# A change to a kernel

A Trainium2 kernel in raw Bass. Each change is traced through the code before it is run; then its result is given, and at the end why.

## The inputs

From the reference program:

~~~python
kernel_name = 'mk_seq_postln_d1_jaxref_r8_4b2c8f'
~~~

The reference program's inputs, by name, type and shape:

~~~text
L0_attn_hidden: float32 [4, 1024, 128]
L0_attn_norm1_w: float32 [128]
L0_attn_norm2_w: float32 [128]
L0_attn_g_wq: float32 [128, 128]
L0_attn_g_kv_down: float32 [128, 32]
L0_attn_g_k_up: float32 [32, 32]
L0_attn_g_v_up: float32 [32, 32]
L0_attn_g_wo: float32 [128, 128]
L0_attn_l_wq: float32 [128, 128]
L0_attn_l_wk: float32 [128, 32]
L0_attn_l_wv: float32 [128, 32]
L0_attn_l_wo: float32 [128, 128]
L0_ffn_sg_w: float32 [256, 128]
L0_ffn_su_w: float32 [256, 128]
L0_ffn_sd_w: float32 [128, 256]
L0_ffn_router_w: float32 [8, 128]
L0_ffn_routing_bias: float32 [8]
L0_ffn_wg: float32 [8, 256, 128]
L0_ffn_wu: float32 [8, 256, 128]
L0_ffn_wd: float32 [8, 128, 256]
~~~

## The kernel

This version passes the check below. Parts that the changes do not touch are left out, as marked.

~~~python
from contextlib import ExitStack
import concourse.bass as bass
from concourse import mybir
F32 = mybir.dt.float32
U32 = mybir.dt.uint32
BF16 = mybir.dt.bfloat16
ALU = mybir.AluOpType
ACT = mybir.ActivationFunctionType
AX = mybir.AxisListType
P = 128
D = 128
HEADS, GROUPS, HD = 16, 4, 8
REP = HEADS // GROUPS
B, S = 4, 1024
TPB = S // P
TILES = B * TPB
WINDOW = 32
CT = 4
CN = CT * P
CHUNKS = TILES // CT
QK = (HEADS + GROUPS) * HD
KV = GROUPS * HD
PROJ = QK + KV
PARTS = 3
ROWS = PARTS * PARTS * HD
KPAD = 96
VW = 32
EXPERTS, FF = 8, 256
# ... lines 29 to 32 left out
BANK = 512
# ... lines 34 to 36 left out
def pair_count(c, par):
    return (c - par) * 8 + (AHEAD + 1) * 16
def prime(engine, semaphore, per):
    engine.nop().then_inc(semaphore, AHEAD * per)
def nth(steps, name):
    return steps.index(name) + 1
BATCH_CHUNKS = TPB // CT
PREPARE = [(0, "square"), (1, "sum"), (2, "invert"), (3, "refine"), (4, "scale", 0), (6, "scale", 1),
           (5, "turn_tokens", 0), (6, "move_tokens", 0), (7, "turn_tokens", 1), (8, "move_tokens", 1),
           (9, "project", 0, 0), (10, "rotate", 0, 0), (11, "project", 0, 1), (12, "rotate", 0, 1),
           (13, "project", 1, 0), (14, "rotate", 1, 0), (15, "project", 1, 1), (16, "rotate", 1, 1)]
PREPARE += [(13, "add", 0), (14, "square_heads", 0), (15, "sum_heads", 0), (16, "invert_heads", 0),
            (17, "normalise", 0), (18, "part1", 0), (19, "rest", 0), (20, "part23", 0),
            (18, "add", 1), (19, "square_heads", 1), (20, "sum_heads", 1), (21, "invert_heads", 1),
            (22, "normalise", 1), (24, "part1", 1), (25, "rest", 1), (26, "part23", 1),
            (21, "turn_parts", 0, 0), (22, "move_parts", 0, 0), (23, "turn_parts", 0, 1), (24, "move_parts", 0, 1),
            (27, "turn_parts", 1, 0), (28, "move_parts", 1, 0), (29, "turn_parts", 1, 1), (30, "move_parts", 1, 1),
# ... lines 54 to 60 left out
PV_LAG = 3
LAYERS = 2
RUNS = LAYERS * B
def slots_of_run(run):
    slots = []
    if run >= B:
        for qt in range(TPB):
            slots.append([("full", run, qt, qt, g, g * BANK) for g in range(3)])
            last = [("full", run, qt, qt, 3, 0)]
            if qt:
                last.append(("corner", run, qt, qt - 1, None, BANK))
            slots.append(last)
        return slots
    for qt in range(TPB):
        for kt in [qt] + list(range(qt)):
            for first in range(0, GROUPS, RING_BANKS):
                slots.append([("full", run, qt, kt, first + k, k * BANK) for k in range(RING_BANKS)])
    return slots
STACK_DMAS = 2 * PARTS * PARTS
def attention_layers(nc, st):
    x, ident, ident_bf, eps, q_dram, k_dram = (
        st[k] for k in ("x", "ident", "ident_bf", "rms_eps", "q_dram", "k_dram"))
    slots, first_slot = [], []
    for run in range(RUNS):
        first_slot.append(len(slots))
        slots += slots_of_run(run)
    first_slot.append(len(slots))
    N = len(slots)
    QTILES = RUNS * TPB
    q_of = lambda it: it[1] * TPB + it[2]
    last_of = {}
    for n, items in enumerate(slots):
        for it in items:
            last_of[q_of(it)] = n
    L1 = first_slot[B]
    score_bank = [n % RING_SLOTS * RING_BANKS if n < L1 else TILE_SLOTS[(n - L1) % 2] for n in range(N)]
    prob_bank = [n % PROB_SLOTS * RING_BANKS if n < L1 else TILE_PROBS[(n - L1) % 4] for n in range(N)]
    banks_of = [-(-(slots[n][-1][-1] + 1) // BANK) for n in range(N)]
    def last_before(bank):
        def overlap(m, n):
            return bank[m] < bank[n] + banks_of[n] and bank[n] < bank[m] + banks_of[m]
        return [max((m for m in range(max(n - 2 * PROB_SLOTS, 0), n) if overlap(m, n)), default=None)
                for n in range(N)]
    score_before, prob_before = last_before(score_bank), last_before(prob_bank)
    order = [q_of(it) for items in slots for it in items]
    weighed_upto = [sum(len(items) for items in slots[:n + 1]) for n in range(N)]
    tile_weighed = [len(order) - order[::-1].index(q) for q in range(QTILES)]
    run_weighed = [weighed_upto[first_slot[run + 1] - 1] for run in range(RUNS)]
    pool_masks, dve_masks, pool_upto, dve_upto = {}, {}, [], []
    for n, items in enumerate(slots):
        diagonal = [it for it in items if it[0] == "full" and it[2] == it[3]]
        if n >= L1 and (n - L1) % 2:
            pool_masks[n] = items
        elif diagonal:
# ... lines 115 to 143 stand in the diff
    SUM, SPLITS = 6, 3
    def layer(run):
        return run // B
    with ExitStack() as ctx:
        def sb(name, shape, dt=F32):
            return ctx.enter_context(nc.sbuf_tensor(name, shape, dt))
        def ps(name, shape, dt=F32):
            return ctx.enter_context(nc.psum_tensor(name, shape, dt))
        def sem(name):
            return ctx.enter_context(nc.semaphore(name))
        def two(name, shape, dt=F32):
            return [sb(f"{name}{p}", shape, dt) for p in range(2)]
        qs, ks, va, vc = (st[k] for k in ("qs", "ks", "va", "vc"))
        v_all = sb("v_all", [P, TILES, KV])
        prob = sb("prob", [P, PROB_BANKS * BANK])
        sums = sb("sums", [P, REP, P])
        rden = sb("rden", [P, REP, GROUPS])
        on = sb("on", [P, GROUPS, REP, HD])
# ... lines 162 to 183 stand in the diff
        squares = sb("squares", [P, 2 * CT * QK])
        sqh = [squares[:, c * CT * QK:(c + 1) * CT * QK] for c in range(2)]
        sq = squares[:, 0:TPB * D].rearrange("p (t d) -> p t d", d=D)
        hs, hi, head_spare = (sb(n, [P, CT * QK // HD]) for n in ("hs", "hi", "head_spare"))
        part = [sb(f"part{i}", [P, CT * QK], BF16) for i in range(PARTS)]
        zq, zk = two("zq", [P, PARTS, CN], BF16), sb("zk", [PARTS * KV, CN], BF16)
        masks_made, values, rows_cleared = sem("masks_made"), sem("values"), sem("rows_cleared")
        corners = [sem(f"corners{p}") for p in range(2)]
        stacks = [sem(f"stacks{p}") for p in range(2)]
        stored = [sem(f"stored{p}") for p in range(2)]
        scored, exped, masked, masked_dve, weighed = (
            sem(n) for n in ("scored", "exped", "masked", "masked_dve", "weighed"))
        post, sums_out, sums_turned, heads_turned, y_ready = (
            sem(n) for n in ("post", "sums_out", "sums_turned", "heads_turned", "y_ready"))
        squared, summed, logged, inverted = (sem(n) for n in ("squared", "summed", "logged", "inverted"))
        xn_ready, xt_turned, xt_ready, projected, rope, roped_ready = (
            sem(n) for n in ("xn_ready", "xt_turned", "xt_ready", "projected", "rope", "roped_ready"))
        head_squared, head_logged, head_inverted, norm, rest_ready, split, turned, parts_out = (
            sem(n) for n in ("head_squared", "head_logged", "head_inverted", "norm", "rest_ready", "split",
                             "turned", "parts_out"))
        def after(engine, semaphore, value):
            if value > 0:
                engine.wait_ge(semaphore, value)
        def post_value(q, name):
            return q * len(POST) + nth(POST, name)
        def chunk_of(unit, c):
            return unit * BATCH_CHUNKS + c
        def rope_value(k, h, name):
            return (2 * k + h) * len(ROPE) + nth(ROPE, name)
        def norm_value(k, name):
            return k * len(NORM) + nth(NORM, name)
        def heads(ap):
            return ap.rearrange("p (n d) -> p n d", d=HD)
        def tiles_of(unit, c=None):
            first = unit % B * TPB
            return slice(first, first + TPB) if c is None else slice(first + c * CT, first + (c + 1) * CT)
        def at_every_step(attend, stages):
            for step in STEPS_ALL:
                attend(step)
                for unit, name, *where in beside.get(step, []):
                    if name in stages:
                        stages[name](unit, *where)
        block = ctx.enter_context(nc.Block())
        @block.sync
        def _(sp):
            def store(unit, c):
                k = chunk_of(unit, c)
                sp.wait_ge(parts_out, 4 * (k + 1))
# ... lines 232 to 235 left out
            def load_stacks(run):
                par = run % 2
# ... lines 238 to 241 left out
                for i in range(PARTS):
                    for j in range(PARTS):
                        rows = slice((i * PARTS + j) * HD, (i * PARTS + j + 1) * HD)
                        sp.dma_start(qs[par][rows, :, :], q_dram[run, i].rearrange("(h d) n -> d h n", d=HD)
                                     ).then_inc(stacks[par], 16)
                        sp.dma_start(ks[par][rows, :, :], k_dram[run, j * KV:(j + 1) * KV].rearrange(
                            "(g d) n -> d g n", d=HD)).then_inc(stacks[par], 16)
            def copy_corners(run):
                sp.wait_ge(values, run + 1)
                for g in range(GROUPS):
                    sp.dma_start(vc[run % 2][g * WINDOW:(g + 1) * WINDOW, :, g, :],
                                 va[run % 2][P - WINDOW:P, :, g, :]).then_inc(corners[run % 2], 16)
# ... lines 254 to 261 left out
            transfers = [(when, 0, store, (unit, *stage[1:])) for unit, stages in enumerate(plans)
                         for when, *stage in stages if stage[0] == "store"]
            for run in range(RUNS):
                free = max(planned[run], first_slot[run - 1] + PV_LAG if run >= 2 else 0)
                transfers.append((free, 1, load_stacks, (run,)))
                if run >= B:
                    transfers.append((free, 2, copy_corners, (run,)))
            transfers.append((planned[1], 3, load_experts, ()))
            for _, _, transfer, where in sorted(transfers, key=lambda t: t[:2]):
# ... lines 271 to 273 left out
        def _(pool):
            def scale(unit, c):
                k = chunk_of(unit, c)
                pool.wait_ge(summed, SUM * (unit + 1))
                after(pool, xt_turned, k)
                pool.tensor_tensor(xn[:], x[:, tiles_of(unit, c), :],
                                   rstd[:, c * CT:(c + 1) * CT].unsqueeze(2).to_broadcast([P, CT, D]),
                                   ALU.mult).then_inc(xn_ready, 1)
            def add(unit, c):
                k = chunk_of(unit, c)
                pool.wait_ge(rope, rope_value(k, 1, "sine_odd"))
                after(pool, norm, norm_value(k - 1, "normed"))
                pool.tensor_tensor(roped[:], tcos[:], tsin[:], ALU.add).then_inc(roped_ready, 1)
            def square_heads(unit, c):
                k = chunk_of(unit, c)
                pool.wait_ge(roped_ready, k + 1)
                after(pool, split, SPLITS * (k - 1))
                pool.tensor_tensor(sqh[c], roped[:], roped[:], ALU.mult).then_inc(head_squared, 1)
            def rest(unit, c):
                pool.wait_ge(split, SPLITS * chunk_of(unit, c) + 1)
                pool.tensor_tensor(sqh[c], sqh[c], part[0][:], ALU.subtract).then_inc(rest_ready, 1)
            def copy_values(run):
                par = run % 2
                pool.wait_ge(rope, rope_value(chunk_of(run, 1), 1, "values"))
                if run >= 2:
                    pool.wait_ge(weighed, run_weighed[run - 2])
                if run >= B + 2:
                    pool.wait_ge(corners[par], GROUPS * 16 * ((run - B) // 2))
                pool.tensor_copy(va[par][:, :, :, 0:HD],
                                 v_all[:, tiles_of(run), :].rearrange("p t (g d) -> p t g d", d=HD)
                                 ).then_inc(values, 1)
# ... lines 305 to 311 left out
            pool.affine_select(out=window[:], in_=window[:], compare_op=ALU.is_ge, fill=0.0, base=WINDOW - 1,
                               pattern=[[-1, P]], channel_multiplier=1).then_inc(masks_made, 1)
            for g in range(GROUPS):
                pool.wait_ge(masks_made, 6 + g)
                rows = edge[g * WINDOW:(g + 1) * WINDOW, :]
                pool.affine_select(out=rows, in_=rows, compare_op=ALU.is_gt, fill=0.0, base=0,
                                   pattern=[[-1, WINDOW]], channel_multiplier=1).then_inc(masks_made, 1)
            pool.wait_ge(masks_made, 6 + GROUPS)
            copy_step = {max(planned[run], first_slot[run - 1] + PV_LAG if run >= 2 else 0): run
                         for run in range(RUNS)}
            def attend(step):
                if step - 1 in pool_masks:
                    n = step - 1
                    pool.wait_ge(exped, n + 1)
                    for it in pool_masks[n]:
                        full = it[0] == "full"
                        mask, width = (window, P) if full else (edge, WINDOW)
                        region = probs_at(n, it[5], REP * width).rearrange("p (r q) -> p r q", r=REP)
                        pool.tensor_tensor(region, region, mask[:].unsqueeze(1).to_broadcast([P, REP, width]),
# ... lines 331 to 333 left out
            at_every_step(attend, {"scale": scale, "add": add, "square_heads": square_heads, "rest": rest})
        @block.scalar
        def _(act):
            def square(unit):
                if unit < B:
                    act.wait_ge(st["x_loaded"][unit], 16)
                else:
                    act.wait_ge(post, post_value((unit - B + 1) * TPB - 1, "added"))
                after(act, split, 2 * SPLITS * unit)
                act.activation(sq, x[:, tiles_of(unit), :], ACT.Square).then_inc(squared, 1)
            def invert(unit):
                act.wait_ge(summed, SUM * unit + 2)
                after(act, xn_ready, 2 * unit)
                act.activation(rstd[:], mean[:], ACT.Ln).then_inc(logged, 1)
                act.wait_ge(logged, unit + 1)
                act.activation(rstd[:], rstd[:], ACT.Exp, scale=-0.5).then_inc(inverted, 1)
            def move_tokens(unit, c):
# ... lines 351 to 357 stand in the diff
                act.wait_ge(norm, norm_value(k, "head_mean"))
                act.activation(hi[:], hs[:], ACT.Ln).then_inc(head_logged, 1)
                act.wait_ge(head_logged, k + 1)
                act.activation(hi[:], hi[:], ACT.Exp, scale=-0.5).then_inc(head_inverted, 1)
            def move_parts(unit, c, h):
                k = chunk_of(unit, c)
                act.wait_ge(turned, 2 * k + h + 1)
# ... lines 365 to 379 stand in the diff
                if prob_before[step] is not None:
                    act.wait_ge(weighed, weighed_upto[prob_before[step]])
                width = sum(REP * (P if it[0] == "full" else WINDOW) for it in slots[step])
                act.activation(probs_at(step, 0, width), scores_at(step, 0, width), ACT.Exp,
                               scale=HD ** -0.5).then_inc(exped, 1)
            nc.scalar.preload_act_table_set("natural_log_exp_and_others")
            at_every_step(attend, {"square": square, "invert": invert, "move_tokens": move_tokens,
                                   "invert_heads": invert_heads,
                                   "move_parts": move_parts})
        @block.vector
        def _(dve):
            def sum_squares(unit):
                dve.wait_ge(squared, unit + 1)
                dve.tensor_reduce(mean[:], sq, AX.X, ALU.add).then_inc(summed, 1)
                dve.wait_ge(summed, SUM * unit + 1)
                dve.tensor_scalar(mean[:], mean[:], 1.0 / D, RMS_EPS, ALU.mult, ALU.add).then_inc(summed, 1)
            def refine(value, of, spare, semaphore, done):
                steps = [(dve.tensor_tensor, spare, value, value, ALU.mult),
                         (dve.tensor_tensor, spare, spare, of, ALU.mult),
                         (dve.tensor_scalar, spare, spare, -0.5, 1.5, ALU.mult, ALU.add),
                         (dve.tensor_tensor, value, value, spare, ALU.mult)]
                for n, (instruction, *operands) in enumerate(steps):
                    if n:
                        dve.wait_ge(semaphore, done + n)
                    instruction(*operands).then_inc(semaphore, 1)
            def refine_tokens(unit):
                dve.wait_ge(inverted, unit + 1)
                refine(rstd[:], mean[:], spare[:], summed, SUM * unit + 2)
            def rotate(unit, c, h):
                k = chunk_of(unit, c)
                dve.wait_ge(projected, 2 * k + h + 1)
# ... lines 411 to 417 stand in the diff
                cols = slice(2 * h * QK, 2 * (h + 1) * QK)
                cs = cos[:, tile:tile + 2, :].unsqueeze(2).to_broadcast([P, 2, QK // HD, HD])
                dve.tensor_tensor(tcos[:, cols].rearrange("p (t h d) -> p t h d", t=2, d=HD),
                                  pq.rearrange("p t (h d) -> p t h d", d=HD), cs, ALU.mult).then_inc(rope, 1)
                out = tsin[:, cols].rearrange("p (t h i two) -> p t h i two", t=2, i=HD // 2, two=2)
                sn = sin[:, tile:tile + 2, :].rearrange("p t (i two) -> p t i two", two=2)
                for to in range(2):
                    dve.tensor_tensor(out[:, :, :, :, to], half[:, :, :, :, 1 - to],
# ... lines 426 to 432 stand in the diff
                dve.tensor_reduce(hs[:], heads(sqh[c]), AX.X, ALU.add).then_inc(norm, 1)
                dve.wait_ge(norm, norm_value(k, "head_sum"))
                dve.tensor_scalar(hs[:], hs[:], 1.0 / HD, RMS_EPS, ALU.mult, ALU.add).then_inc(norm, 1)
            def normalise(unit, c):
                k = chunk_of(unit, c)
                dve.wait_ge(head_inverted, k + 1)
                refine(hi[:], hs[:], head_spare[:], norm, norm_value(k, "head_mean"))
                dve.wait_ge(norm, norm_value(k, "head_scale"))
                dve.tensor_tensor(heads(sqh[c]), heads(roped[:]),
                                  hi[:].unsqueeze(2).to_broadcast([P, CT * QK // HD, HD]),
                                  ALU.mult).then_inc(norm, 1)
            def part1(unit, c):
                k = chunk_of(unit, c)
                dve.wait_ge(norm, norm_value(k, "normed"))
                after(dve, turned, 2 * k)
                dve.tensor_copy(part[0][:], sqh[c]).then_inc(split, 1)
            def part23(unit, c):
                k = chunk_of(unit, c)
                dve.wait_ge(rest_ready, k + 1)
                dve.tensor_copy(part[1][:], sqh[c]).then_inc(split, 1)
                dve.wait_ge(split, SPLITS * k + 2)
                dve.tensor_tensor(part[2][:], sqh[c], part[1][:], ALU.subtract).then_inc(split, 1)
# ... lines 455 to 464 stand in the diff
                                  rden[:].unsqueeze(3).to_broadcast([P, REP, GROUPS, HD]),
# ... lines 466 to 477 stand in the diff
                mask = window if dve_masks[n][0][1] >= B else band
                region = probs_at(n, at_col, width * P).rearrange("p (r q) -> p r q", q=P)
                dve.tensor_tensor(region, region, mask[:].unsqueeze(1).to_broadcast([P, width, P]),
                                  ALU.mult).then_inc(masked_dve, 1)
# ... lines 482 to 492 stand in the diff
                for _, do, which in sorted(work.get(step, []), key=lambda w: (w[0], w[2])):
                    do(which)
            at_every_step(attend, {"sum": sum_squares, "refine": refine_tokens, "rotate": rotate, "sum_heads": sum_heads,
# ... lines 496 to 535 stand in the diff
                if n == first_slot[run]:
                    pe.wait_ge(stacks[par], (run // 2 + 1) * STACK_DMAS * 16)
                if score_before[n] is not None:
                    pe.wait_ge(exped, score_before[n] + 1)
                for kind, _, qt, kt, g, at_col in slots[n]:
                    if kind == "full":
                        last = pe.matmul(scores_at(n, at_col, REP * P).rearrange("p (r q) -> p r q", q=P),
                                         ks[par][:, g, kt * P:(kt + 1) * P],
                                         qs[par][:, g * REP:(g + 1) * REP, qt * P:(qt + 1) * P],
                                         start=True, stop=True)
                        continue
                    for h in range(GROUPS):
                        last = pe.matmul(scores_at(n, at_col, REP * WINDOW)[h * WINDOW:(h + 1) * WINDOW, :].rearrange(
                                             "p (r q) -> p r q", r=REP),
                                         ks[par][:, h, (kt + 1) * P - WINDOW:(kt + 1) * P],
                                         qs[par][:, h * REP:(h + 1) * REP, qt * P:qt * P + WINDOW],
                                         start=True, stop=True)
                last.then_inc(scored, 1)
            def weigh(m):
                run = slots[m][0][1]
                par = run % 2
                if m == first_slot[run]:
                    pe.wait_ge(values, run + 1)
                    if run >= B:
                        pe.wait_ge(corners[par], GROUPS * 16 * ((run - B) // 2 + 1))
                pe.wait_ge(exped, m + 2)
                after(pe, masked, pool_upto[m + 1])
                after(pe, masked_dve, dve_upto[m + 1])
                for n, it in [(n, it) for n in (m, m + 1) for it in slots[n]]:
                    kind, _, qt, kt, g, at_col = it
# ... lines 566 to 610 stand in the diff
HT = TILES // HALVES
HC = CHUNKS // HALVES
BLOCKS = 2 * HT + EXPERTS
PAIRS = HALVES * BLOCKS // 2
SHARED = HT // 2
FIRST_ROUTED, FIRST_LAST = SHARED, SHARED + PAIRS
ALL_PAIRS = FIRST_LAST + SHARED
SCAN = 8
RING = 4
LOOPS = {SHARED + 6: 5}
BEGIN_AT = {c: -10 + c for c in range(HC)} | dict(zip(range(HC, CHUNKS), (0, 1, 3, 4)))
PICK_AT = {0: {"logit": -4, "first": -3, "second": -3, "ranks": -2, "slots": -2, "blocks": -1, "weights": -1},
           1: {"logit": 7, "first": 8, "second": 9, "ranks": 10, "slots": 11, "blocks": 12, "weights": 13}}
END_AT = {f: SHARED + 26 + 4 * f for f in range(HC)} | dict(zip(range(HC, CHUNKS), (53, 56, 58, 60)))
STEPS = range(-10, 64)
def at_every_step(engine, work, load=None, take=None):
    step = STEPS[0]
    while step in STEPS:
        if step in LOOPS:
            if load:
                load(step, 0)
            with engine.Fori(0, LOOPS[step]) as i:
# ... lines 633 to 635 left out
                for k in range(RING):
                    work(step + k, t)
# ... lines 638 to 640 left out
        else:
            work(step, 0)
            step += 1
def at(table, step, after=0):
    return [c for c, begin in table.items() if begin + after == step]
def expert_phase(nc, ins, out, st):
    x, ident = st["x"], st["ident"]
    weights, w_router, bias, rank = (st[k] for k in ("weights", "w_router", "bias", "rank"))
    R_DVE = ["sum", "mean", "center"]
# ... lines 650 to 656 left out
    with ExitStack() as ctx:
        def sb(name, shape, dt=F32):
            return ctx.enter_context(nc.sbuf_tensor(name, shape, dt))
        def ps(name, shape, dt=F32):
            return ctx.enter_context(nc.psum_tensor(name, shape, dt))
        def sem(name):
            return ctx.enter_context(nc.semaphore(name))
# ... lines 664 to 671 left out
        small = {n: sb(f"route_{n}", [P, HT, EXPERTS]) for n in
                 ("logit", "exp", "one_plus", "prob", "is_", "place", "pick1", "others", "pick2", "picks",
# ... lines 674 to 683 left out
        earlier, ones = sb("earlier", [P, P]), sb("ones", [P, P])
# ... lines 685 to 698 left out
        ps_gu = [ps(f"ps_gu{p}", [P, 2, 2 * FF]) for p in range(2)]
        ps_h = ps("ps_h", [P, 2, 2, P])
        ps_y = ps("ps_y", [P, CT, D])
        ps_x = ps("ps_x", [P, CT, D])
        ps_r = ps("ps_r", [P, 4, HT, EXPERTS])
# ... lines 704 to 740 left out
        def _(pool):
# ... lines 742 to 752 left out
            def scale(c):
# ... lines 754 to 782 left out
            for fn, c in ([(scale, c) for c in range(HC)]
                          + [(dispatch, 0), (scale, 4), (dispatch, 1), (scale, 5), (dispatch, 2), (scale, 6),
                             (scale, 7), (dispatch, 3)] + [(dispatch, c) for c in range(HC, CHUNKS)]):
# ... lines 786 to 793 left out
        def _(act):
# ... lines 795 to 805 left out
            def move_rows(m, i, p):
                act.wait_ge(rows_turned, count(m + i, 1, 1 + RING))
                act.wait_ge(gates, count(m + i, 1, FIRST_ROUTED - 1))
                act.activation(rows_t[p][:].rearrange("p (t n) -> p t n", n=P), ps_x[:, 0:2, :], ACT.Copy
                               ).then_inc(rows_moved, 1)
            def move_hidden(n, i, p):
                act.wait_ge(h_turned, count(n + i, 1, 1))
                act.wait_ge(downs, count(n + i, 1, -1))
                act.activation(hidden_t[p][:], ps_h[:], ACT.Copy).then_inc(h_moved, 1)
# ... lines 815 to 818 left out
            def work(step, i):
# ... lines 820 to 831 left out
                for c in at(BEGIN_AT, step, 2):
                    act.wait_ge(r_turned, c + 1)
                    act.activation(tokens_t[:, c * CN:(c + 1) * CN], ps_x[:], ACT.Copy).then_inc(r_moved, 1)
                for h in at({h: t["logit"] for h, t in PICK_AT.items()}, step):
                    act.wait_ge(p_dve, picked(h, "logit"))
                    act.activation(small["exp"][:], small["logit"][:], ACT.Exp, scale=-1.0).then_inc(p_exped, 1)
# ... lines 838 to 844 left out
            at_every_step(act, work)
        @block.vector
        def _(dve):
# ... lines 848 to 859 left out
            def move_y(n, i):
# ... lines 861 to 865 left out
                else:
                    t = first_tile(n)
                    dve.tensor_tensor(acc[:, t:t + 2, :], token[:, t:t + 2, :], ps_y[:, 0:2, :], ALU.add
                                      ).then_inc(y_out, 1)
            class Steps:
                def __init__(self, steps, semaphore, value):
                    self.steps, self.semaphore, self.value = steps, semaphore, value
                def __call__(self, name, instruction, *operands):
                    before = self.value(nth(self.steps, name) - 1)
                    if not isinstance(before, int) or before:
                        dve.wait_ge(self.semaphore, before)
                    instruction(*operands).then_inc(self.semaphore, 1)
            def center(step, total, to):
                step("mean", dve.tensor_reduce, total[:], to[:], AX.X, ALU.add)
                step("center", dve.scalar_tensor_tensor, to[:], total[:].unsqueeze(2).to_broadcast([P, CT, D]),
                     -1.0 / D, to[:], ALU.mult, ALU.add)
            def variance(step, squares, var):
                step("var", dve.tensor_reduce, var[:], squares[:], AX.X, ALU.add)
                step("var_eps", dve.tensor_scalar, var[:], var[:], 1.0 / D, LN_EPS, ALU.mult, ALU.add)
            def pick(h, stage):
# ... lines 886 to 890 left out
                if stage == "logit":
                    dve.wait_ge(r_logits, (h + 1) * HC)
                    step("logit", dve.tensor_tensor, r["logit"][:], ps_r[:, 0], tiles(bias), ALU.add)
                if stage == "first":
                    dve.wait_ge(p_exped, h + 1)
                    step("one_plus", dve.tensor_scalar, r["one_plus"][:], r["exp"][:], 1.0, None, ALU.add)
# ... lines 897 to 963 left out
            def work(step, i):
# ... lines 965 to 972 left out
                    chain("sum", dve.tensor_tensor, centered[c % 2][:], x[:, c * CT:(c + 1) * CT, :],
                          x_in[:, c * CT:(c + 1) * CT, :], ALU.add)
# ... lines 975 to 996 left out
        def _(pe):
# ... lines 998 to 1017 left out
            def gate_up(n, i, p):
# ... lines 1019 to 1022 left out
                for t, e in enumerate(weights_of):
                    tile = rows_t[p][:, t * P:(t + 1) * P] if routed(n) else \
                        tokens_t[:, (first_tile(n) + t) * P:(first_tile(n) + t + 1) * P]
                    last = pe.matmul(ps_gu[p][:, t, :], tile, weights[:, bass.ds(e, 2 * FF)],
                                     start=True, stop=True)
                last.then_inc(gates, 1)
            def turn_rows(n, i):
# ... lines 1030 to 1032 left out
                for t in range(2):
                    last = pe.transpose(ps_x[:, t, :], rows[m % RING][:, t, :], ident[:])
                last.then_inc(rows_turned, 1)
            def down(n, i, p):
# ... lines 1037 to 1039 left out
                for t, e in enumerate(weights_of):
                    for f in range(2):
                        last = pe.matmul(ps_y[:, t, :], hidden_t[p][:, t, f, :],
                                         weights[:, bass.ds(e + (2 * FF + f * D), D)], start=(f == 0), stop=(f == 1))
                last.then_inc(downs, 1)
            def turn_hidden(n, i, p):
                pe.wait_ge(hiddens, count(n + i, 1, 1))
                pe.wait_ge(h_moved, count(n + i, 1, 0))
                for t in range(2):
                    for f in range(2):
                        last = pe.transpose(ps_h[:, t, f, :], hidden[p][:, t, f * P:(f + 1) * P], ident[:])
                last.then_inc(h_turned, 1)
            def work(step, i):
# ... lines 1053 to 1070 left out
                for c in at(BEGIN_AT, step, 2):
# ... lines 1072 to 1074 left out
                    for t in range(CT):
                        last = pe.transpose(ps_x[:, t, :], token[:, c * CT + t, :], ident[:])
                    last.then_inc(r_turned, 1)
# ... lines 1078 to 1080 left out
                    for t in range(CT):
                        at_tile = c * CT + t
                        last = pe.matmul(ps_r[:, 0, at_tile % HT, :], tokens_t[:, at_tile * P:(at_tile + 1) * P],
                                         w_router[:], start=True, stop=True)
                    last.then_inc(r_logits, 1)
# ... lines 1086 to 1090 left out
def setup_phase(nc, ins, st):
    with ExitStack() as ctx:
# ... lines 1093 to 1095 left out
        loaded, latent_loaded, made, folded = (
            ctx.enter_context(nc.semaphore(n)) for n in ("loaded", "latent_loaded", "made", "folded"))
# ... lines 1098 to 1130 left out
        def _(pool):
            pool.memset(st["zeros"][:], 0.0).then_inc(made, 1)
            pool.memset(st["ident"][:], 0.0).then_inc(made, 1)
            pool.memset(st["ident_bf"][:], 0.0).then_inc(made, 1)
            pool.memset(st["rms_eps"][:], RMS_EPS).then_inc(made, 1)
            for p in range(2):
                pool.memset(st["va"][p][:], 0.0).then_inc(made, 1)
                pool.memset(st["vc"][p][:], 0.0).then_inc(made, 1)
            pool.wait_ge(made, 8)
            for p in range(2):
                pool.memset(st["va"][p][:, :, :, HD:HD + 1], 1.0).then_inc(made, 1)
# ... lines 1142 to 1150 left out
        def _(dve):
            dve.wait_ge(folded, 1)
            dve.tensor_copy(st["wall"][0][:, D:PROJ], ps_w[:]).then_inc(folded, 1)
            dve.wait_ge(folded, 2)
def program(nc, ins, out):
    with ExitStack() as ctx:
        def sb(name, shape, dt=F32):
            return ctx.enter_context(nc.sbuf_tensor(name, shape, dt))
        st = {
            "x": sb("x", [P, TILES, D]),
            "ident": sb("ident", [P, P]), "ident_bf": sb("ident_bf", [P, P], BF16),
            "rms_eps": sb("rms_eps", [P, 1]),
            "wall": [sb(f"wall{n}", [P, PROJ]) for n in range(2)],
            "wo": [sb(f"wo{n}", [P, D]) for n in range(2)],
            "norm_w": [sb(f"norm_w{n}", [P, 1]) for n in range(2)],
# ... lines 1166 to 1168 left out
        st.update(
            weights=sb("weights", [P, (1 + EXPERTS) * WEIGHTS]),
            multiples=sb("multiples", [P, HT]), numbers=sb("numbers", [P, BLOCKS]), zeros=sb("zeros", [P, D]),
            expert_ins=ins, x_loaded=[ctx.enter_context(nc.semaphore(f"x_in_batch{b}")) for b in range(B)],
            padded=ctx.enter_context(nc.semaphore("padded")),
            x_rows=nc.dram_tensor("x_rows", [HALVES * BLOCKS * P, D], F32).ap(),
            w_router=sb("w_router", [P, EXPERTS]), bias=sb("bias", [P, EXPERTS]), rank=sb("rank", [P, EXPERTS]),
            experts_loaded=ctx.enter_context(nc.semaphore("experts_loaded")),
            hidden_tiles=ins["hidden"].rearrange("b (t p) d -> p (b t) d", p=P))
        with ExitStack() as both:
            st.update(
                qs=[both.enter_context(nc.sbuf_tensor(f"qs{p}", [KPAD, HEADS, S], BF16)) for p in range(2)],
                ks=[both.enter_context(nc.sbuf_tensor(f"ks{p}", [KPAD, GROUPS, S], BF16)) for p in range(2)],
                va=[both.enter_context(nc.sbuf_tensor(f"va{p}", [P, TPB, GROUPS, VW], F32)) for p in range(2)],
                vc=[both.enter_context(nc.sbuf_tensor(f"vc{p}", [P, TPB, GROUPS, VW], F32)) for p in range(2)],
                q_dram=nc.dram_tensor("q_parts", [RUNS, PARTS, HEADS * HD, S], BF16).ap(),
                k_dram=nc.dram_tensor("k_parts", [RUNS, PARTS * KV, S], BF16).ap())
# ... lines 1186 to 1223 left out
~~~

## The check

Each version is built for the chip and then run in the instruction-level simulator with its race detector on. The run must end, and the outputs must be finite and agree with the reference within bounds. A version can fail by a data race, a semaphore race, a deadlock, NaN or inf, wrong values, a read of memory that it has not written, or a refusal by the build. The simulator fills memory that was never written with NaN and refuses most reads of bytes that still belong to an earlier tile. The race detector takes semaphore waits and drains, with what follows from them, as order. Queue order serves between TensorE's matmuls and transposes, except in the row-tile case below; on another engine it does not order a compute instruction's write after an earlier compute instruction's read, whatever the distance. It also counts as data races, when nothing orders them, two engines on one PSUM bank and 32-partition quadrant, reads included; two matmuls from different row tiles of one tiling mode into one bank and quadrant; and two Pool instructions in which different Q7 cores both read or both write the same 16 partitions, the cores being counted from each operand's start partition. A wait on an engine's compute instruction covers its earlier compute instructions. Most reads of SBUF or PSUM bytes last written under another tensor's name are refused, padding included.

## Change 1, to the kernel above

~~~diff
--- before.py
+++ after.py
@@ -115,29 +115,38 @@
             dve_masks[n] = diagonal
         pool_upto.append(sum(len(m) for m in pool_masks.values()))
         dve_upto.append(len(dve_masks))
-    turn_step, free_step = [], 0
+    first_weighed = [min(n for n in range(N) if q_of(slots[n][0]) == q) + 1 + PV_LAG for q in range(QTILES)]
+    stages_of_end, added_step = [], []
     for q in range(QTILES):
-        turn_step.append(max(last_of[q] + PV_LAG + 1, free_step))
-        free_step = turn_step[q] + 2
-    added_step = [turn_step[(run + 1) * TPB - 1] + 3 for run in range(RUNS)]
-    turning = {turn_step[q] + k for q in range(B * TPB) for k in (-1, 0, 1, 2)}
+        pause = 2 if q < B * TPB and q % TPB >= 3 else 1
+        begin = max(last_of[q] + PV_LAG + pause, added_step[-1] if q else 0)
+        stages_of_end.append([begin, begin + pause, begin + 2 * pause])
+        added_step.append(begin + 2 * pause)
+    def spare_bank(unit, step):
+        if unit == RUNS - 1:
+            return 2
+        done = sum(added < step for added in added_step)
+        limit = first_weighed[done + 1] if done + 1 < QTILES else step + 2
+        return (done + 1) % 2 if step + 1 < limit else None
+    bank_for = {}
     def plan(unit, begin):
         stages, shift = [], 0
-        for when, *stage in sorted(PREPARE, key=lambda stage: stage[0]):
-            if stage[0] in ("turn_tokens", "project", "turn_parts"):
-                while unit < RUNS - 1 and begin + when + shift in turning:
+        for when, name, *place in sorted(PREPARE, key=lambda stage: stage[0]):
+            if name in ("turn_tokens", "project", "turn_parts"):
+                while spare_bank(unit, begin + when + shift) is None:
                     shift += 1
-            stages.append((begin + when + shift, *stage))
+                bank_for[unit, name, *place] = spare_bank(unit, begin + when + shift)
+            stages.append((begin + when + shift, name, *place))
         return stages
     plans = [plan(0, -PREPARE_STEPS - 1)]
     for unit in range(1, RUNS):
-        plans.append(plan(unit, max(plans[-1][-1][0] + 1, added_step[unit - B] + 1 if unit >= B else 0)))
+        plans.append(plan(unit, max(plans[-1][-1][0] + 1, added_step[(unit - B + 1) * TPB - 1] + 1 if unit >= B else 0)))
     beside = {}
     for unit, stages in enumerate(plans):
         for when, *stage in stages:
             beside.setdefault(when, []).append((unit, *stage))
     planned = [stages[-1][0] + 1 for stages in plans]
-    STEPS_ALL = range(plans[0][0][0], max(turn_step[-1] + 3, max(beside) + 1))
+    STEPS_ALL = range(plans[0][0][0], max(added_step[-1], max(beside)) + 1)
     POST = ["denominators", "heads", "heads_moved", "added"]
     ROPE = ["cosine", "sine_even", "sine_odd", "values"]
     NORM = ["head_sum", "head_mean", "head_square", "head_product", "head_factor", "head_scale", "normed"]
@@ -162,22 +171,21 @@
         ot = sb("ot", [P, P])
         band, edge, window = sb("band", [P, P]), sb("edge", [P, WINDOW]), sb("window", [P, P])
         ps_s = ps("ps_s", [P, RING_SLOTS * RING_BANKS * BANK])
-        ps_v = ps("ps_v", [P, REP, P])
-        ps_m = ps("ps_m", [P, REP, P])
+        ps_v = [ps(f"ps_v{p}", [P, REP, P]) for p in range(2)]
         def scores_at(n, at_col, width):
             first = score_bank[n] * BANK + at_col
             return ps_s[:, first:first + width]
         def probs_at(n, at_col, width):
             first = prob_bank[n] * BANK + at_col
             return prob[:, first:first + width]
-        def side(unit):
-            return ps_s[:, 5 * BANK:6 * BANK] if unit == RUNS - 1 else ps_m[:].rearrange("p r n -> p (r n)")
-        def side_tokens(unit):
-            return side(unit).rearrange("p (t d) -> p t d", d=D)
-        def side_projected(unit):
-            return side(unit).rearrange("p (t d) -> p t d", t=2)
-        def side_parts(unit):
-            return side(unit).bitcast(BF16).rearrange("p (t i n) -> p t i n", t=2, n=P)
+        def side(bank):
+            return ps_s[:, 5 * BANK:6 * BANK] if bank == 2 else ps_v[bank][:].rearrange("p r n -> p (r n)")
+        def side_tokens(unit, c):
+            return side(bank_for[unit, "turn_tokens", c])
+        def side_projected(unit, c, h):
+            return side(bank_for[unit, "project", c, h]).rearrange("p (t d) -> p t d", t=2)
+        def side_parts(unit, c, h):
+            return side(bank_for[unit, "turn_parts", c, h]).bitcast(BF16).rearrange("p (t i n) -> p t i n", t=2, n=P)
         mean, rstd, spare = (sb(n, [P, TPB]) for n in ("mean", "rstd", "spare"))
         xn, xt = sb("xn", [P, CT, D]), two("xt", [P, CN])
         tcos, tsin, roped = (sb(n, [P, CT * QK]) for n in ("tcos", "tsin", "roped"))
@@ -351,7 +359,7 @@
                 k = chunk_of(unit, c)
                 act.wait_ge(xt_turned, k + 1)
                 after(act, projected, 2 * (k - 1))
-                act.activation(xt[c][:], side(unit), ACT.Copy, scale=st["norm_w"][layer(unit)][:]
+                act.activation(xt[c][:], side_tokens(unit, c), ACT.Copy, scale=st["norm_w"][layer(unit)][:]
                                ).then_inc(xt_ready, 1)
             def invert_heads(unit, c):
                 k = chunk_of(unit, c)
@@ -365,15 +373,15 @@
                 after(act, stored[c], 32 * unit)
                 after(act, stored[1 - c], 32 * (unit + c))
                 act.activation(zq[c][:].rearrange("p i (t n) -> p t i n", n=P)[:, 2 * h:2 * h + 2],
-                               side_parts(unit)[:, :, 0:PARTS, :], ACT.Copy).then_inc(parts_out, 1)
+                               side_parts(unit, c, h)[:, :, 0:PARTS, :], ACT.Copy).then_inc(parts_out, 1)
                 act.activation(zk[:].rearrange("p (t n) -> p t n", n=P)[:, 2 * h:2 * h + 2],
-                               side_parts(unit)[0:PARTS * KV, :, PARTS, :], ACT.Copy).then_inc(parts_out, 1)
+                               side_parts(unit, c, h)[0:PARTS * KV, :, PARTS, :], ACT.Copy).then_inc(parts_out, 1)
             def attend(step):
                 for q in range(B * TPB, QTILES):
-                    if last_of[q] + PV_LAG + 1 == step:
+                    if last_of[q] + PV_LAG == step:
                         act.wait_ge(weighed, tile_weighed[q])
                         act.wait_ge(sums_turned, q)
-                        act.activation(sums[:], ps_v[:], ACT.Copy).then_inc(sums_out, 1)
+                        act.activation(sums[:], ps_v[q % 2][:], ACT.Copy).then_inc(sums_out, 1)
                 if not 0 <= step < N:
                     return
                 act.wait_ge(scored, step + 1)
@@ -411,7 +419,7 @@
                 after(dve, roped_ready, k)
                 if unit >= B:
                     dve.wait_ge(values, unit - B + 1)
-                pq = side_projected(unit)[:, :, 0:QK]
+                pq = side_projected(unit, c, h)[:, :, 0:QK]
                 half = pq.rearrange("p t (h i two) -> p t h i two", i=HD // 2, two=2)
                 tile = c * CT + 2 * h
                 cos, sin = st["cos"][layer(unit)], st["sin"][layer(unit)]
@@ -426,7 +434,7 @@
                                       sn[:, :, :, to].unsqueeze(2).to_broadcast([P, 2, QK // HD, HD // 2]),
                                       ALU.mult).then_inc(rope, 1)
                 at_tile = unit % B * TPB + tile
-                dve.tensor_copy(v_all[:, at_tile:at_tile + 2, :], side_projected(unit)[:, :, QK:PROJ]).then_inc(rope, 1)
+                dve.tensor_copy(v_all[:, at_tile:at_tile + 2, :], side_projected(unit, c, h)[:, :, QK:PROJ]).then_inc(rope, 1)
             def sum_heads(unit, c):
                 k = chunk_of(unit, c)
                 dve.wait_ge(head_squared, k + 1)
@@ -455,10 +463,10 @@
             def sums_of(q):
                 dve.wait_ge(weighed, tile_weighed[q])
                 after(dve, sums_turned, q)
-                dve.tensor_copy(sums[:], ps_v[:]).then_inc(sums_out, 1)
+                dve.tensor_copy(sums[:], ps_v[q % 2][:]).then_inc(sums_out, 1)
             def heads_of(q):
                 dve.wait_ge(sums_turned, q + 1)
-                by_group = ps_m[:].rearrange("p r (g v) -> p r g v", v=VW)
+                by_group = ps_v[q % 2][:].rearrange("p r (g v) -> p r g v", v=VW)
                 dve.reciprocal(rden[:], by_group[:, :, :, HD]).then_inc(post, 1)
                 dve.wait_ge(post, post_value(q, "denominators"))
                 dve.tensor_tensor(on[:].rearrange("p g r d -> p r g d"), by_group[:, :, :, 0:HD],
@@ -466,12 +474,12 @@
                                   ALU.mult).then_inc(post, 1)
             def move_heads(q):
                 dve.wait_ge(heads_turned, q + 1)
-                dve.tensor_copy(ot[:], ps_m[:, 0, :]).then_inc(post, 1)
+                dve.tensor_copy(ot[:], ps_v[q % 2][:, 0, :]).then_inc(post, 1)
             def add_tokens(q):
                 dve.wait_ge(y_ready, q + 1)
                 at_tile = q % TILES
                 tile = x[:, at_tile:at_tile + 1, :]
-                dve.tensor_tensor(tile, tile, ps_m[:, 1:2, :], ALU.add).then_inc(post, 1)
+                dve.tensor_tensor(tile, tile, ps_v[q % 2][:, 1:2, :], ALU.add).then_inc(post, 1)
             def mask_slot(n):
                 dve.wait_ge(exped, n + 1)
                 at_col, width = dve_masks[n][0][5], len(dve_masks[n]) * REP
@@ -482,11 +490,12 @@
             dve.wait_ge(masks_made, 6 + GROUPS)
             work = {}
             for q in range(QTILES):
-                work.setdefault(turn_step[q] + 2, []).append((0, add_tokens, q))
+                turn_at, heads_at, add_at = stages_of_end[q]
+                work.setdefault(add_at, []).append((0, add_tokens, q))
                 if q < B * TPB:
                     work.setdefault(last_of[q] + PV_LAG, []).append((2, sums_of, q))
-                work.setdefault(turn_step[q], []).append((3, heads_of, q))
-                work.setdefault(turn_step[q] + 1, []).append((3, move_heads, q))
+                work.setdefault(turn_at, []).append((3, heads_of, q))
+                work.setdefault(heads_at, []).append((3, move_heads, q))
             for n in dve_masks:
                 work.setdefault(n + 1, []).append((1, mask_slot, n))
             def attend(step):
@@ -496,40 +505,40 @@
                                    "normalise": normalise, "part1": part1, "part23": part23})
         @block.tensor
         def _(pe):
-            readers = [[], [(exped, L1)]]
-            def wait_for_readers(unit):
-                for semaphore, value in readers[unit == RUNS - 1]:
-                    pe.wait_ge(semaphore, value)
+            reader = [None, None, (exped, L1)]
+            def wait_for_reader(bank):
+                if reader[bank]:
+                    pe.wait_ge(*reader[bank])
             def turn_tokens(unit, c):
                 k = chunk_of(unit, c)
                 pe.wait_ge(xn_ready, k + 1)
-                wait_for_readers(unit)
+                wait_for_reader(bank_for[unit, "turn_tokens", c])
                 for t in range(CT):
-                    last = pe.transpose(side_tokens(unit)[:, t, :], xn[:, t, :], ident[:])
+                    last = pe.transpose(side_tokens(unit, c)[:, t * P:(t + 1) * P], xn[:, t, :], ident[:])
                 last.then_inc(xt_turned, 1)
-                readers[unit == RUNS - 1] = [(xt_ready, k + 1)]
+                reader[bank_for[unit, "turn_tokens", c]] = (xt_ready, k + 1)
             def project_tokens(unit, c, h):
                 k = chunk_of(unit, c)
                 pe.wait_ge(xt_ready, k + 1)
-                wait_for_readers(unit)
+                wait_for_reader(bank_for[unit, "project", c, h])
                 for t in range(2):
                     at_col = (2 * h + t) * P
-                    last = pe.matmul(side_projected(unit)[:, t, 0:PROJ], xt[c][:, at_col:at_col + P], st["wall"][layer(unit)][:],
+                    last = pe.matmul(side_projected(unit, c, h)[:, t, 0:PROJ], xt[c][:, at_col:at_col + P], st["wall"][layer(unit)][:],
                                      start=True, stop=True)
                 last.then_inc(projected, 1)
-                readers[unit == RUNS - 1] = [(rope, rope_value(k, h, "values"))]
+                reader[bank_for[unit, "project", c, h]] = (rope, rope_value(k, h, "values"))
             def turn_parts(unit, c, h):
                 k = chunk_of(unit, c)
                 pe.wait_ge(split, SPLITS * (k + 1))
-                wait_for_readers(unit)
+                wait_for_reader(bank_for[unit, "turn_parts", c, h])
                 for t in range(2):
                     at_col = (2 * h + t) * QK
                     for i in range(PARTS):
-                        pe.transpose(side_parts(unit)[:, t, i, :], part[i][:, at_col:at_col + HEADS * HD], ident_bf[:])
-                        last = pe.transpose(side_parts(unit)[i * KV:(i + 1) * KV, t, PARTS, :],
+                        pe.transpose(side_parts(unit, c, h)[:, t, i, :], part[i][:, at_col:at_col + HEADS * HD], ident_bf[:])
+                        last = pe.transpose(side_parts(unit, c, h)[i * KV:(i + 1) * KV, t, PARTS, :],
                                             part[i][:, at_col + HEADS * HD:at_col + QK], ident_bf[:])
                 last.then_inc(turned, 1)
-                readers[unit == RUNS - 1] = [(parts_out, 2 * (2 * k + h + 1))]
+                reader[bank_for[unit, "turn_parts", c, h]] = (parts_out, 2 * (2 * k + h + 1))
             def score(n):
                 run = slots[n][0][1]
                 par = run % 2
@@ -566,45 +575,45 @@
                     q = q_of(it)
                     first = kt == qt
                     if first and g == 0:
-                        after(pe, sums_out, q)
+                        wait_for_reader(q % 2)
                     if kind == "full":
-                        pe.matmul(ps_v[g * VW:(g + 1) * VW, :, :], va[par][:, kt, g, :],
+                        pe.matmul(ps_v[q % 2][g * VW:(g + 1) * VW, :, :], va[par][:, kt, g, :],
                                   probs_at(n, at_col, REP * P).rearrange("p (r q) -> p r q", q=P),
                                   start=first, stop=(qt == 0 if run >= B else kt == max(qt - 1, 0))
                                   ).then_inc(weighed, 1)
                         continue
                     for h in range(GROUPS):
-                        last = pe.matmul(ps_v[h * VW:(h + 1) * VW, :, 0:WINDOW], vc[par][:, kt, h, :],
+                        last = pe.matmul(ps_v[q % 2][h * VW:(h + 1) * VW, :, 0:WINDOW], vc[par][:, kt, h, :],
                                          probs_at(n, at_col, REP * WINDOW).rearrange(
                                              "p (r q) -> p r q", r=REP), start=False, stop=True)
                     last.then_inc(weighed, 1)
             def turn_sums(q):
                 pe.wait_ge(sums_out, q + 1)
-                wait_for_readers(0)
                 for r in range(REP):
-                    last = pe.transpose(ps_m[:, r, :], sums[:, r, :], ident[:])
+                    last = pe.transpose(ps_v[q % 2][:, r, :], sums[:, r, :], ident[:])
                 last.then_inc(sums_turned, 1)
             def turn_heads(q):
                 pe.wait_ge(post, post_value(q, "heads"))
-                pe.transpose(ps_m[:, 0, :], on[:].rearrange("p g r d -> p (g r d)"), ident[:]
+                pe.transpose(ps_v[q % 2][:, 0, :], on[:].rearrange("p g r d -> p (g r d)"), ident[:]
                              ).then_inc(heads_turned, 1)
             def project_heads(q):
                 pe.wait_ge(post, post_value(q, "heads_moved"))
-                pe.matmul(ps_m[:, 1, :], ot[:], st["wo"][q // (B * TPB)][:], start=True, stop=True
+                pe.matmul(ps_v[q % 2][:, 1, :], ot[:], st["wo"][q // (B * TPB)][:], start=True, stop=True
                           ).then_inc(y_ready, 1)
-                readers[0] = [(post, post_value(q, "added"))]
-            turn_at = {step: q for q, step in enumerate(turn_step)}
+                reader[q % 2] = (post, post_value(q, "added"))
+            turn_at, heads_at, project_at = ({stages[k]: q for q, stages in enumerate(stages_of_end)}
+                                             for k in range(3))
             def attend(step):
-                if step - 2 in turn_at:
-                    project_heads(turn_at[step - 2])
+                if step in project_at:
+                    project_heads(project_at[step])
                 if 0 <= step < N:
                     score(step)
                 if 0 <= step - PV_LAG < N and (step - PV_LAG) % 2:
                     weigh(step - PV_LAG - 1)
                 if step in turn_at:
                     turn_sums(turn_at[step])
-                if step - 1 in turn_at:
-                    turn_heads(turn_at[step - 1])
+                if step in heads_at:
+                    turn_heads(heads_at[step])
             pe.wait_ge(st["padded"], 4 * 16)
             at_every_step(attend, {"turn_tokens": turn_tokens, "project": project_tokens, "turn_parts": turn_parts})
 HALVES = 2
~~~

### Trace

1. Hunks in order.
- Planning: `turn_step` becomes `stages_of_end` and `added_step`; `first_weighed`, `spare_bank` and `bank_for` are new.
- PSUM: `ps_v` and `ps_m` become `ps_v[0]` and `ps_v[1]`, one bank each; the `side_*` views now go by stage.
- ACT: `move_tokens` and `move_parts` read the new views; `sums` is copied at `last_of[q] + PV_LAG`, one step earlier.
- DVE: `rotate` reads the new views; `sums_of`, `heads_of`, `move_heads` and `add_tokens` read `ps_v[q % 2]`; the last three take their steps from `stages_of_end`.
- PE: `reader` has one entry per bank; `weigh`, `turn_sums`, `turn_heads` and `project_heads` use `ps_v[q % 2]`; `turn_sums` loses its reader wait.

2. Space and legality. Two `[P, REP, P]` fp32 tensors are 2 KiB each, one PSUM bank apiece, as `ps_v` and `ps_m` were. `side_tokens` is now flat; `[:, t * P:(t + 1) * P]` gives the same 128 columns. PE writes PSUM, and DVE and ACT read it, so the operands are legal.

3. Slots of layer 1. RING_BANKS is set in left-out lines. The groups come in ranges of `RING_BANKS` out of 4, and `side` names bank 5 of `ps_s`. Two banks per slot with three ring slots fits this; six one-bank slots would fit too, so a place independent of the value is also sought in step 7. With two, each (qt, kt) gives 2 slots and a run has 72. The last slots of q = 0..7 are 1, 5, 11, 19, 29, 41, 55, 71.

4. Stage times by hand.
- q=0: begin 1+3+1 = 5, stages 5, 6, 7.
- q=1: 9, 10, 11. q=2: 15, 16, 17.
- q=3, pause 2: 24, 26, 28. q=4: 34, 36, 38. q=5: 46, 48, 50. q=6: 60, 62, 64.
- q=7: begin 71+3+2 = 76, stages 76, 78, 80.
- q=8: max(77, 80) = 80, stages 80, 81, 82.

First weighing steps are the first slot + 4: q=2 at 10, q=3 at 16, q=4 at 24, q=5 at 34, q=6 at 46, q=7 at 60, q=8 at 76, q=9 at 78.

5. Question: is bank q % 2 released before tile q+2 starts there? Early trips hold: q=2 at 10 against added 7; q=5 at 34 against 28; q=8 at 76 against 64. At the run boundary, q=9 starts at 78, while q=7 in the same bank 1 is added only at 80. PE at step 78 issues `weigh(74)` into `ps_v[1]`, then `turn_heads(7)`, also into `ps_v[1]`. `reader[1]` becomes `(post, post_value(7, "added"))` only in `project_heads(7)` at step 80. `wait_for_reader(1)` at 78 therefore waits for an older reader.

6. Does another wait order DVE's read in `heads_of(7)` before that matmul? `heads_of(7)` waits `sums_turned` >= 8, set by PE at step 76, then reads `ps_v[1]` at DVE step 76.
- `weigh(74)` waits `exped` 76, ACT's slot 75, issued at ACT step 75.
- It waits `masked_dve` for slots 74 and 75. Slot 75's mask is DVE work at step 76 with key 1, ahead of `heads_of` with key 3, so it does not cover the reads.
- Side stages on PE could bring a DVE wait. At steps 75 to 77 `done` is 7 and the limit is `first_weighed[8]` = 76, so `spare_bank` gives None and nothing is placed on PE there.

Nothing printed orders the reads of bank 1 before the write. The Trainium skill's PSUM page says that two engines on one bank and quadrant at once are a collision, and that the hardware does not arbitrate. The later `turn_heads(7)` transpose also overwrites columns of tile 9's partial sums.

7. The start of layer 2, whatever RING_BANKS is. q=31: last slot L1-1, pause 2, stages L1+4, L1+6, L1+8. q=33 shares bank 1, has first slot L1+2 and is first weighed at L1+6. The same overlap appears: DVE reads of `heads_of(31)` at step L1+4 against `weigh(L1+2)`. Its `exped` wait reaches slot L1+3. Slot L1+2's DVE mask is at step L1+3, before `heads_of(31)`. The odd slot is Pool's, and its product needs only the exponentials. The unordered pair does not depend on the unseen constant.

8. Is there a cycle later? q=32 begins at max(L1+5, L1+8) = L1+8. ACT at step L1+6 copies sums for q=33 and first waits `sums_turned` >= 33, which `turn_sums(32)` supplies at PE step L1+8. In that PE step `score(L1+8)` comes first and waits `exped` for at least slot L1+6, since `TILE_SLOTS[(n - L1) % 2]` repeats every two slots. ACT issues the exponential of L1+6 only after its blocked wait. PE waits for ACT and ACT for PE: a deadlock. It lies at step L1+8, after `weigh` of step L1+6 has run.

9. Remaining places. `sums` stays single: `sums_of(q)` waits `sums_turned` >= q, and `turn_sums` waits `sums_out` >= q+1, so its reuse is ordered. Dropping the reader wait from `turn_sums` is covered, since the bank's contents at that point are the sums just copied. `side(2)` still waits `(exped, L1)` at first.

10. Weighing. Two faults stand: bank reuse without a wait on the earlier tile's end (step 78, or at the latest L1+6), and the ACT/PE cycle at L1+8. The bank reuse is met first, and the conflicting accesses have no order on any schedule. Corrupted values would follow, but the race detector should speak first. The forecast is a data race on `ps_v[1]` between PE's `weigh` and DVE's `heads_of`, with the deadlock as the second possibility.

Verdict before the run: it fails with a data race (chance of passing: 3 in 100).

### Result

The version failed with a data race.

~~~text
PsumBankConflict: PSUM bank conflict (core 0): PE WRITE(ps_v1) and the earlier DVE READ(ps_v1) both use PSUM bank 7, partitions 0-31, and nothing orders them: the earlier instruction is DVE instruction #182 and engine PE is only synchronized with DVE instructions through #180.
Prior Instruction I-2498 : DVE Reciprocal wait:S[sums_turned]>=8 out=[dt.float32@rden_set:[[16, 128], [1, 16]]] in=[dt.float32@ps_v1_set+8:[[512, 128], [32, 16]]]  update:S[post]++1
Current Instruction I-4338 :  PE Matmult wait:S[rope]>=40 out=[dt.float32@ps_v1_set:[[512, 32], [1, 512]]] in=[dt.float32@prob_set+2048:[[6144, 128], [1, 512]], dt.float32@va1_set+128:[[1024, 128], [1, 32]]] start_tensor_calc=True stop_tensor_calc=False tile_size=(128, 32) tile_position=(0, 0)  update:S[weighed]++1
Prior Instruction Traceback:
  File 
~~~

## Trying a fix

Step 5 found this fault. DVE #182, waiting `sums_turned` >= 8, is `heads_of(7)`'s Reciprocal; the PE matmul's `rope` >= 40 is the older reader left in `reader[1]`. Pause 1 for every run's last tile adds q=7 at 77 and q=31 at L1+5, also removing step 8's cycle.

~~~diff
--- before.py
+++ after.py
@@ -119,5 +119,5 @@
     stages_of_end, added_step = [], []
     for q in range(QTILES):
-        pause = 2 if q < B * TPB and q % TPB >= 3 else 1
+        pause = 2 if q < B * TPB and 3 <= q % TPB < TPB - 1 else 1
         begin = max(last_of[q] + PV_LAG + pause, added_step[-1] if q else 0)
         stages_of_end.append([begin, begin + pause, begin + 2 * pause])
~~~

Tile 7 now ends in stages 75, 76, 77, before tile 9 weighs at 78; tile 31 adds at L1+5 against L1+6. `reader[1]` then names the right `added`. `turn_sums(32)` moves to L1+5, ahead of ACT's copy for q=33. The risk is the shifted side plan: steps such as 80 become spare, and left-out lines fix where it starts. Counted by hand, with likely starts, every unit still ends before its run is scored. Chance of passing: 85 in 100.

The patched version passed the check.

The pass confirms that pause 1 cures the reuse of bank 1: `project_heads(7)` is issued at 77, before `weigh(74)` at 78, so the wait really covers tile 7. It gives up the two-step spacing for the last tile of layer 1's four runs and keeps the rest. That step 8's cycle would have struck was never run, nor was the patched version on a chip. The forecast's unit ends rest on likely starts, since `PREPARE_STEPS` is left out.

## Why change 1 failed

The rule is in the check and on the Trainium skill's PSUM page: two engines on one bank and quadrant need an order between them. Before the change the end stages used `ps_m` while the next tiles were weighed into `ps_v`. `weigh` waited on `sums_out`, and `turn_sums` on the readers of `ps_m`. A chip would be harmed: that page says the hardware does not arbitrate and colliding reads return wrong data.

The trace in hindsight. The forecast was right. Step 5 decided it, and step 6 named the very pair. Step 3 took two-bank slots from a left-out `RING_BANKS`, and the result supports it: with one-bank slots tile 7 would be added at step 152, the step that weighs tile 9, with `project_heads(7)` going first, so the wait would be on `post`. Step 7's layer-2 overlap and step 8's ACT/PE cycle at L1+8 recount correctly but were not reached. The patched version has neither: tile 31 runs at L1+3, L1+4, L1+5, and `turn_sums(32)` at L1+5, ahead of ACT's wait at L1+6.

To carry over. When two PSUM banks alternate by tile and the guard is a build-time `reader` entry, check for every tile, and with most care at a run boundary where the next tiles are short, that the old tile's last stage is issued before the tile two later first writes that bank; a late entry makes the wait an older one.
